# A change to a kernel

A Trainium2 kernel in Tile. Each change is traced through the code before it is run; then its result is given, and at the end why.

## The inputs

From the reference program:

~~~python
kernel_name = 'mk_seq_preln_d2_jaxref_r8_d3afc8'
~~~

The reference program's inputs, by name, type and shape:

~~~text
L0_attn_x: float32 [8, 512, 128]
L0_attn_wq: float32 [128, 16, 64]
L0_attn_bq: float32 [16, 64]
L0_attn_wk: float32 [128, 16, 64]
L0_attn_bk: float32 [16, 64]
L0_attn_wv: float32 [128, 16, 64]
L0_attn_bv: float32 [16, 64]
L0_attn_wo: float32 [16, 64, 128]
L0_attn_bo: float32 [128]
L0_ffn_w_gate: float32 [352, 128]
L0_ffn_w_up: float32 [352, 128]
L0_ffn_w_down: float32 [128, 352]
L1_attn_Wq: float32 [128, 16, 8]
L1_attn_Wk: float32 [128, 16, 8]
L1_attn_Wv: float32 [128, 16, 8]
L1_attn_Wout: float32 [16, 8, 128]
L1_ffn_norm_w: float32 [128]
L1_ffn_w1: float32 [512, 128]
L1_ffn_w3: float32 [512, 128]
L1_ffn_w2: float32 [128, 512]
L1_ffn_gate_w: float32 [8, 128]
L1_ffn_a1: float32 [8, 16, 128]
L1_ffn_b1: float32 [8, 512, 16]
L1_ffn_a3: float32 [8, 16, 128]
L1_ffn_b3: float32 [8, 512, 16]
L1_ffn_a2: float32 [8, 16, 512]
L1_ffn_b2: float32 [8, 128, 16]
~~~

## The kernel

This version passes the check below. Parts that the changes do not touch are left out, as marked.

~~~python
from contextlib import ExitStack
import concourse.bass as bass
import concourse.tile as tile
from concourse import mybir
from concourse._compat import with_exitstack
from concourse.bass import ts
from concourse.masks import make_identity
F32 = mybir.dt.float32
F32R = mybir.dt.float32r
BF16 = mybir.dt.bfloat16
U32 = mybir.dt.uint32
AF = mybir.ActivationFunctionType
ALU = mybir.AluOpType
AX = mybir.AxisListType
P = 128
NB = 8
S = 512
NT = S // P
D = 128
HD0 = 1024
NC0 = HD0 // P
FF = 352
FP = 384
NF0 = FP // P
H1 = 16
NG = 4
E = 8
R = 16
FM = 512
NFM = FM // P
VW = 10
NEG = -1.0e30
class View:
    def __init__(self, buf, shape, path=()):
        self.buf, self.shape, self.path = buf, tuple(shape), path
    def _new(self, shape, *step):
        return View(self.buf, shape, (*self.path, step))
    def __getitem__(self, key):
        keys = key if isinstance(key, tuple) else (key,)
        shape, at = [], 0
        for k in keys:
            n = self.shape[at]
            if isinstance(k, slice):
                shape.append(len(range(*k.indices(n))))
            elif not isinstance(k, int):
                shape.append(k.size)
            at += 1
        return self._new((*shape, *self.shape[at:]), "__getitem__", (key,), {})
    def rearrange(self, pattern, **sizes):
        left, right = pattern.split("->")
        asked, at = dict(sizes), 0
        for group in _groups(left):
            n, free = self.shape[at], []
            for name in group:
                if name in sizes:
                    n //= sizes[name]
                else:
                    free.append(name)
            for name in free:
                sizes[name] = n
            at += 1
        shape = []
        for group in _groups(right):
            n = 1
            for name in group:
                n *= sizes[name]
            shape.append(n)
        return self._new(shape, "rearrange", (pattern,), asked)
    def unsqueeze(self, d):
        return self._new((*self.shape[:d], 1, *self.shape[d:]), "unsqueeze", (d,), {})
    def to_broadcast(self, shape):
        return self._new(shape, "to_broadcast", (list(shape),), {})
    def bitcast(self, dtype):
        return self._new(self.shape, "bitcast", (dtype,), {})
    def real(self):
        v = self.buf.place
        for name, a, k in self.path:
            v = getattr(v, name)(*a, **k)
        return v
# ... lines 80 to 93 left out
    def __init__(self, tag=None, place=None):
        self.tag, self.place = tag, place
        self.writer, self.readers = None, []
        self.first, self.users = None, {}
class Step:
    def __init__(self, number, engine, lane):
        self.number, self.engine, self.rank, self.lane = number, engine, 0.0, lane
        self.calls, self.needs, self.takes, self.uses = [], {}, [], {}
        self.cost, self.slow, self.port, self.size = 0.0, 0.0, False, 0
        self.start = self.end = None
TWO_PORTS = ("tensor_tensor", "scalar_tensor_tensor", "tensor_scalar", "tensor_copy")
class Plan:
    HOP = {"tensor": 0.1, "gpsimd": 0.1, "vector": 0.1, "scalar": 0.1, "sync": 0.2}
    def __init__(self, nc):
        self.nc, self.steps, self.open = nc, [], None
        self.lane, self.tags, self.psum = None, {}, ()
        self.engines = {n: Engine(self, n) for n in (*self.HOP, "either")}
    def tag(self, name, places):
        self.tags[name] = list(places)
# ... lines 113 to 134 left out
    def fixed(self, place):
        return View(Buf(place=place), place.shape)
    def one_go(self):
        return OneGo(self)
    def together(self):
        return Together(self)
    def span(self, lane, low, high):
        return Span(self, lane, low, high)
    def add(self, engine, method, a, k):
        step = self.open
        if step is None:
# ... lines 146 to 164 left out
        elif engine in ("vector", "either") and method in TWO_PORTS:
# ... lines 166 to 175 left out
    def reads(self, step, buf):
        assert buf.writer is not None or buf.tag is None
        if buf.writer is not None and buf.writer is not step:
            step.needs[buf.writer] = True
        buf.readers.append(step)
        self.used(step, buf)
    def writes(self, step, buf):
        for s in (buf.writer, *buf.readers):
            if s is not None and s is not step:
                step.needs[s] = True
        buf.writer, buf.readers = step, []
        if buf.first is None and buf.tag is not None:
            buf.first = step
            step.takes.append(buf)
        self.used(step, buf)
    def used(self, step, buf):
        buf.users[step] = True
        step.uses[buf] = True
    def ordered(self):
        free = {tag: list(range(len(places))) for tag, places in self.tags.items()}
        slots = {}
        left = {s: len(s.needs) for s in self.steps}
        then = {s: [] for s in self.steps}
        for s in self.steps:
# ... lines 200 to 202 left out
        for s in self.steps:
            for b in s.uses:
                users[b] = len(b.users)
        ready_at = {s: 0.0 for s in self.steps}
        waiting = {e: [] for e in self.engines}
# ... lines 208 to 210 left out
        turns = {}
        for s in sorted(self.steps, key=lambda s: (s.rank, s.number), reverse=True):
            for b in s.takes:
                turns.setdefault((s.lane, b.tag), []).append(b)
# ... lines 215 to 217 left out
        ends = []
        now, done, order, stuck = 0.0, 0, [], False
        while done < len(self.steps):
            for e in self.HOP:
                while busy[e] <= now:
                    best, kept = None, set()
                    shared = waiting["either"] if e in ("vector", "gpsimd") else []
                    ready = [s for s in (*waiting[e], *shared) if ready_at[s] <= now]
                    for s in sorted(ready, key=lambda s: (s.rank, s.number)):
                        if s.port and port > now:
# ... lines 228 to 231 left out
                        if not all(
                            all(b in turns[s.lane, t][-len(bs) :] for b in bs)
                            for t, bs in asked.items()
                        ):
                            continue
                        if all(
                            (t not in kept or stuck) and len(free[t]) >= len(bs) for t, bs in asked.items()
                        ):
                            best = s
                            break
                        kept.update(asked)
                    if best is None:
                        break
                    s, stuck = best, False
                    waiting[s.engine].remove(s)
                    if s.engine == "either":
                        s.engine = e
                        s.cost = s.slow if e == "gpsimd" else s.cost
                    for b in s.takes:
                        slots[b] = free[b.tag].pop(0)
# ... lines 252 to 254 left out
                    if e == "sync":
                        moved = max(moved, s.end) + s.size / DMA_RATE
                        s.end = moved + 1.6
                    if s.port:
# ... lines 259 to 262 left out
                    for n in then[s]:
                        left[n] -= 1
                        hop = self.HOP[e] if n.engine != e or e == "sync" else 0.0
                        ready_at[n] = max(ready_at[n], s.end + hop)
                        if not left[n]:
                            waiting[n.engine].append(n)
            times = [t for t, _, _ in ends if t > now]
            times += [busy[e] for e in self.HOP if busy[e] > now]
            times += [port] if port > now else []
            times += [ready_at[s] for w in waiting.values() for s in w if ready_at[s] > now]
            if done < len(self.steps):
                assert times or not stuck, "no step can go on"
                stuck = not times
# ... lines 276 to 288 left out
    def issue(self):
        for s in self.ordered():
            for b in s.takes:
                b.place = self.tags[b.tag][self.slots[b]]
            e = getattr(self.nc, s.engine)
            for method, a, k in s.calls:
                if method is None:
                    continue
                a = [x.real() if isinstance(x, View) else x for x in a]
                k = {n: x.real() if isinstance(x, View) else x for n, x in k.items()}
                getattr(e, method)(*a, **k)
class OneGo:
    def __init__(self, plan):
        self.plan = plan
    def __enter__(self):
        p = self.plan
        assert p.open is None
        p.open = Step(len(p.steps), None, p.lane)
        p.steps.append(p.open)
    def __exit__(self, *_):
        self.plan.open = None
class Together:
    def __init__(self, plan):
        self.plan = plan
    def __enter__(self):
        self.first = len(self.plan.steps)
    def __exit__(self, *_):
        some = self.plan.steps[self.first :]
        for s in some[1:]:
            for n in s.needs:
                if n not in some:
                    some[0].needs[n] = True
class Span:
    def __init__(self, plan, lane, low, high):
        self.plan, self.lane, self.low, self.high = plan, lane, low, high
    def __enter__(self):
        self.plan.lane = self.lane
        self.first = len(self.plan.steps)
    def __exit__(self, *_):
        steps = self.plan.steps[self.first :]
        total, done = sum(s.cost for s in steps) or 1.0, 0.0
        for s in steps:
            s.rank = self.low + (self.high - self.low) * done / total
            done += s.cost
class Nc:
    def __init__(self, plan):
        for name, engine in plan.engines.items():
            setattr(self, name, engine)
class Engine:
    def __init__(self, plan, name):
        self.plan, self.name = plan, name
    def __getattr__(self, method):
        return lambda *a, **k: self.plan.add(self.name, method, a, k)
LAG = 1.0
DMA_RATE = 200e3
DENSE = 1.1
def _free(v):
    n = 1
    for s in v.shape[1:]:
        n *= s
    return n
def cost(engine, method, out, ins, a, k):
    n = _free(out)
    wide = max([n] + [_free(v) for v in ins])
    if engine == "tensor":
        if method == "transpose":
            return 0.12
        lhs, rhs = (list(a) + [k.get("lhsT"), k.get("rhs")])[1:3]
        rows, cols, n = lhs.shape[0], _free(lhs), _free(rhs)
        if BF16 in (getattr(lhs, "dtype", None), getattr(rhs, "dtype", None)):
            return 0.08
        if rows == 32:
            return 0.055 + n * 0.125e-3
        if rows <= 64:
            return 0.09 + n * 0.25e-3
        if n < 16:
            return 0.2
        if cols < 64:
            return 0.035 + n * 0.42e-3
        return DENSE * (0.04 + n * 1.66e-3)
    if engine == "vector":
        if method == "reciprocal":
            return 0.06 + n * 6.3e-3
        if method == "tensor_scalar":
            return 0.14 + n * 0.57e-3
        if method == "bn_stats":
            return 0.21
        return 0.12 + wide * 1.05e-3
    if engine == "scalar":
        at_each = [k.get(w) for w in ("bias", "scale")]
        return 0.13 + wide * 0.79e-3 + sum(
            t for v, t in zip(at_each, (0.05, 0.1)) if v is not None and not isinstance(v, float)
        )
    if engine == "gpsimd":
        if method == "affine_select":
            return 0.42
        if method == "memset":
            return 0.12
        if k.get("op") == ALU.pow or ALU.pow in a:
            return 1.15
        return 0.1 + n * 2.3e-3
    return 0.45
LANES = ("linear", "fp4", "attention", "routing")
SBUF = (
    ("x", [P, NT, D], 6, F32),
    *((f"st {lane}", [P, NT, 6], 1, F32) for lane in LANES),
    *((f"mv {lane}", [P, NT, 2], 2, F32) for lane in LANES),
    *((f"s4 {lane}", [P, NT], 10, F32) for lane in LANES),
    ("s1", [P, 1], 12, F32),
    ("xn", [P, NT, D], 1, F32),
    ("xnT", [P, S], 1, F32),
    ("kf", [P, S], 2, F32),
    ("qf", [P, S], 7, F32),
    ("z", [P, S], 3, F32),
    ("r", [P, S], 1, F32),
    ("y", [P, S], 2, F32),
    ("wk_o", [P, D], 5, F32),
    ("xf", [P, NT, D], 2, F32),
    ("xfT", [P, S], 1, F32),
    ("sc", [P, 44], 4, F32),
    ("qa", [P, 704], 2, F32),
    ("h", [P, 2, FF], 2, F32),
    ("hq", [P, 2, FP], 2, F32),
    ("hqT", [P, NF0, P], 2, F32),
    ("xa", [P, NT, D], 1, F32),
    ("xr", [P, NT, D], 1, F32),
    ("xaT", [P, S], 1, F32),
    ("qk", [P, 2, S], 2, F32R),
    ("on", [P, NT, D], 1, F32),
    ("oT", [P, NT, P], 2, F32),
    ("mx", [P, 4, NT], 2, F32),
    ("m2", [P, 4, 2, NT], 2, F32R),
    ("mr", [32, P], 2, F32R),
    ("rz", [P, NT * 4], 2, F32),
    ("pr", [P, 2, S], 4, F32),
    ("tT", [P, S], 1, F32),
    ("pb", [P, NT, E], 1, F32),
    ("mk", [P, 2, S], 1, BF16),
    ("top", [P, 2, NT], 1, F32),
    ("oh", [P, NT, E], 2, F32),
    ("ohr", [P, NT, E, R], 1, BF16),
# ... lines 430 to 465 left out
):
    dev = tc.nc
    plan = Plan(dev)
    PSUM = bass.MemoryType.PSUM
    const = ctx.enter_context(tc.tile_pool(name="const", bufs=1))
    sums = ctx.enter_context(tc.tile_pool(name="sums", bufs=1, space=PSUM))
    def places(name, shape, count, dtype=F32, pool=None):
        plan.tag(name, [
            (pool or const).tile(list(shape), dtype, name=f"{name}_{i}", tag=f"{name}_{i}")
            for i in range(count)
        ])
    plan.psum = ("pair", "mid", "ahead")
    places("pair", [P, 2, 512], 2, pool=sums)
    places("mid", [P, 512], 1, pool=sums)
    places("ahead", [P, 512], 3, pool=sums)
# ... lines 481 to 484 left out
    def load(name, src):
        t = plan.fixed(const.tile(list(src.shape), F32, name=name, tag=name))
        nc.sync.dma_start(t, src)
        return t
    def load_parts(name, src, n):
        return [
            load(f"{name}{i}", src[:, n * i : n * i + n]) for i in range(src.shape[1] // n)
        ]
    def load_x(b):
        t = plan.tile("x", [P, NT, D])
        nc.sync.dma_start(t, x[b].rearrange("(t p) d -> p t d", p=P))
        return t
    xs = {}
    with plan.span("loads", -3.0, -2.0):
        xs[0] = load_x(0)
        bqkv_sb = load("bqkv_sb", bqkv)
        wqkv = [], [], []
        wo_sb = []
        for i in range(4):
            cols = slice(256 * i, 256 * i + 256)
            for parts, name, w in zip(wqkv, "qkv", (wq, wk, wv)):
                parts.append(load(f"w{name}{i}", w[:, cols]))
# ... lines 507 to 510 left out
        ].rearrange("p (i c d) -> p i c d", i=3, c=NF0)
        dev.gpsimd.memset(wst[:, 0:2, 2, :], 0.0)
        dev.gpsimd.memset(wst[:, 2, 2, :], 0.0)
        wst = [plan.fixed(wst[:, i]) for i in range(3)]
        for i, w in enumerate((w_gate, w_up)):
            with plan.one_go():
                nc.sync.dma_start(wst[i][:, 0:2, :], w[0:256].rearrange("(c p) d -> p c d", p=P))
                nc.sync.dma_start(wst[i][0:96, 2, :], w[256:FF])
        nc.sync.dma_start(wst[2].rearrange("p c d -> p (c d)")[:, 0:FF], w_down)
        wide = plan.fixed(plan.tags["act"][0].rearrange("p i (h c) -> p i h c", c=32))
        with plan.one_go():
            for i, w in enumerate((aq, ak)):
                nc.sync.dma_start(wide[:, i], w.rearrange("d (h c) -> d h c", c=32))
        av_sb = load("av_sb", av)
# ... lines 525 to 537 left out
    aqk_sb = plan.fixed(const.tile([P, 2, H1, 8], F32, name="aqk_sb", tag="aqk_sb"))
    aq_sb, ak_sb = (aqk_sb[:, i].rearrange("p h c -> p (h c)") for i in range(2))
    ident = const.tile([P, P], F32, name="ident", tag="ident")
    make_identity(dev, ident)
    ident16 = const.tile([P, P], BF16, name="ident16", tag="ident16")
    dev.vector.tensor_copy(ident16, ident)
    mask_q = const.tile([P, P], BF16, name="mask_q", tag="mask_q")
    dev.gpsimd.memset(mask_q, 0.0)
    dev.gpsimd.affine_select(
        out=mask_q, in_=mask_q, pattern=[[-1, P]], compare_op=ALU.is_ge,
        fill=NEG, base=0, channel_multiplier=1,
    )
    neghalf = const.tile([P, NT], F32, name="neghalf", tag="neghalf")
    dev.gpsimd.memset(neghalf, -0.5)
    rank = const.tile([P, NT, E], F32, name="rank", tag="rank")
    for e in range(E):
        dev.gpsimd.memset(rank[:, :, e : e + 1], float(E - e))
    eps_sb = const.tile([P, 1], F32, name="eps_sb", tag="eps_sb")
    dev.gpsimd.memset(eps_sb, 1e-6)
    one_sb = const.tile([P, 1], F32, name="one_sb", tag="one_sb")
    dev.gpsimd.memset(one_sb, 1.0)
    vas = [const.tile([P, NT, H1, VW], F32, name=f"va{i}", tag=f"va{i}") for i in range(2)]
    for t in vas:
        dev.gpsimd.memset(t, 0.0)
        dev.gpsimd.memset(t[:, :, :, 8:9], 1.0)
    NKT = 4
    kTs = [const.tile([P, S], F32R, name=f"kT{i}", tag=f"kT{i}") for i in range(NKT)]
    qTs = [const.tile([P, S], F32R, name=f"qT{i}", tag=f"qT{i}") for i in range(NKT)]
    wT = const.tile([P, 3, NF0, P], F32, name="wT", tag="wT")
    vas = [plan.fixed(t) for t in vas]
    kTs = [plan.fixed(t) for t in kTs]
    qTs = [plan.fixed(t) for t in qTs]
    wT = plan.fixed(wT)
    memory = ctx.enter_context(tc.tile_pool(name="memory", bufs=1, space=bass.MemoryType.DRAM))
    stacks = [
        plan.fixed(memory.tile([2, 4, P, S], F32, name=f"stacks{i}", tag=f"stacks{i}"))
        for i in range(2)
    ]
    one_go, together, new = plan.one_go, plan.together, plan.tile
    def rsqrt_plus(src, eps):
        t = new(f"s4 {plan.lane}", [P, NT])
        nc.vector.tensor_scalar(t, src, eps, None, ALU.add)
        o = new(f"s4 {plan.lane}", [P, NT])
        nc.gpsimd.tensor_tensor(o, t, neghalf, ALU.pow)
        return o
    def ln_stats(xt):
        st = new(f"st {plan.lane}", [P, NT, 6])
        mv = new(f"mv {plan.lane}", [P, NT, 2])
        for t in range(NT):
            nc.vector.bn_stats(st[:, t, :], xt[:, t, :])
        for t in range(NT):
            nc.vector.bn_aggr(mv[:, t, :], st[:, t, :])
        return mv, rsqrt_plus(mv[:, :, 1], 1e-5)
    def ln_apply(dst, xt, mv, rstd):
        off = new(f"s4 {plan.lane}", [P, NT])
        nc.vector.scalar_tensor_tensor(off, mv[:, :, 0], -1.0, rstd, ALU.mult, ALU.mult)
        for t in range(NT):
            nc.scalar.activation(
                dst[:, t, :], xt[:, t, :], AF.Identity,
                bias=off[:, t : t + 1], scale=rstd[:, t : t + 1],
            )
    def transposed(src, n, tag):
        pt = new(tag, [P, 512])
        with one_go():
            for t in range(n):
                nc.tensor.transpose(pt[:, ts(t, P)], src[:, t, :], ident)
        return pt[:, 0 : n * P]
    def normed_T(xt, tag, xn_tag, xnT_tag):
        xn = new(xn_tag, [P, NT, D])
        ln_apply(xn, xt, *ln_stats(xt))
        xnT = new(xnT_tag, [P, S])
        nc.scalar.copy(xnT, transposed(xn, NT, tag))
        return xnT
    def swish(dst, gate, up):
        nc.scalar.activation(dst, gate, AF.Tanh, scale=0.5)
        nc.vector.scalar_tensor_tensor(dst, dst, 1.0, gate, ALU.add, ALU.mult)
        nc.vector.scalar_tensor_tensor(dst, dst, 0.5, up, ALU.mult, ALU.mult)
    def linear_attention(b):
        xnT = normed_T(xs[b], "ahead", "xn", "xnT")
        def elu(c, i, w, tag, **accum):
            pw = new("ahead", [P, S])
            nc.tensor.matmul(pw, w[c // 2][:, ts(c % 2, P)], xnT, start=True, stop=True)
            f = new(tag, [P, S])
            bias = bqkv_sb[:, i, c : c + 1]
            nc.scalar.activation(f, pw, AF.Relu, bias=bias)
            nc.scalar.activation(pw, pw, AF.Exp, bias=bias)
            nc.vector.scalar_tensor_tensor(f, pw, -1.0, f, ALU.add, ALU.min, **accum)
            return f
        def features(c):
            ks, kv, kb = (new("s1", [P, 1]) for _ in range(3))
            kf = elu(c, 1, wqkv[1], "kf", accum_out=ks)
            nc.vector.tensor_scalar(ks, ks, float(S), None, ALU.add)
            pw = new("ahead", [P, S])
            nc.tensor.matmul(
                pw, wqkv[2][c // 2][:, ts(c % 2, P)], xnT, start=True, stop=True
            )
            nc.vector.scalar_tensor_tensor(pw, kf, 1.0, pw, ALU.add, ALU.mult, accum_out=kv)
            nc.vector.tensor_scalar(
                kb, ks, bqkv_sb[:, 2, c : c + 1], kv, ALU.mult, ALU.add
            )
            qf = elu(c, 0, wqkv[0], "qf")
            nc.scalar.activation(qf, qf, AF.Identity, bias=one_sb)
            z = new("z", [P, S])
            nc.scalar.activation(z, qf, AF.Identity, bias=eps_sb, scale=ks)
            wk_o = new("wk_o", [P, D])
            nc.scalar.activation(wk_o, wo_sb[c // 2][:, c % 2, :], AF.Copy, scale=kb)
            return qf, z, wk_o
        def products(c):
            (q0, z0, w0), (q1, z1, w1) = features(c), features(c + 1)
            r = new("r", [P, S])
            nc.either.tensor_tensor(r, z0, z1, ALU.mult)
            nc.either.tensor_tensor(q0, q0, z1, ALU.mult)
            nc.either.tensor_tensor(q1, q1, z0, ALU.mult)
            for part in (slice(0, 256), slice(256, S)):
                nc.vector.reciprocal(r[:, part], r[:, part])
            nc.either.tensor_tensor(q0, q0, r, ALU.mult)
            nc.either.tensor_tensor(q1, q1, r, ALU.mult)
            return [(w0, q0), (w1, q1)]
        return [p for c in range(0, NC0, 2) for p in products(c)]
    def linear_out(b, pairs):
        y = new("y", [P, S])
        for half in range(2):
            po = new("ahead", [P, S])
            with together():
                for i, (wk_o, qz) in enumerate(pairs[4 * half : 4 * half + 4]):
                    nc.tensor.matmul(po, wk_o, qz, start=(i == 0), stop=(i == 3))
            if half == 0:
                nc.scalar.activation(y, po, AF.Identity, bias=bo_sb)
            else:
                nc.vector.tensor_tensor(y, po, y, ALU.add)
        g = new("y", [P, S])
        nc.scalar.activation(g, y, AF.Square)
        nc.vector.tensor_scalar(g, g, 0.044715, 1.0, ALU.mult, ALU.add)
        nc.either.tensor_tensor(g, g, y, ALU.mult)
        nc.scalar.activation(g, g, AF.Tanh, scale=0.7978845608028654)
        nc.vector.scalar_tensor_tensor(g, g, 1.0, y, ALU.add, ALU.mult)
        pt = transposed(g.rearrange("p (t d) -> p t d", t=NT), NT, "ahead")
        xf = xs[b].rearrange("p t d -> p (t d)")
        nc.vector.scalar_tensor_tensor(xf, pt, 0.5, xf, ALU.mult, ALU.add)
    def quantised(dst, src):
        rows = dst.shape[1]
        n = src.shape[1]
        nb = n // 16
# ... lines 681 to 684 left out
        m = new("qa", [P, n])
        nc.vector.tensor_reduce(sc, src3, AX.X, ALU.max, apply_absolute_value=True)
        nc.vector.tensor_scalar(sc, sc, 1.0 / 6.0, 1e-12, ALU.mult, ALU.max)
        nc.vector.reciprocal(rs, sc)
        nc.vector.tensor_scalar(rs, rs, 1.0 - 2.0 ** -24, None, ALU.mult)
        nc.either.tensor_tensor(
            a.rearrange("p (k i) -> p k i", i=16), src3,
            rs.unsqueeze(2).to_broadcast([P, nb, 16]), ALU.mult,
        )
        nc.vector.tensor_scalar(
            m.bitcast(U32), a.bitcast(U32), 0x7F800000, None, ALU.bitwise_and
        )
        nc.vector.tensor_scalar(m, m, 1.0, 1.5 * 2.0 ** 22, ALU.max, ALU.mult)
        nc.either.tensor_tensor(a, a, m, ALU.add)
        nc.either.tensor_tensor(a, a, m, ALU.subtract)
        nc.either.tensor_tensor(
            dst, a.rearrange("p (a k i) -> p a k i", a=rows, i=16),
            sc.rearrange("p (a k) -> p a k", a=rows).unsqueeze(3).to_broadcast(
                [P, rows, nb // rows, 16]
            ),
            ALU.mult,
        )
    def fp4_weights():
        for i in range(3):
            wqt = new("hq", [P, NF0, D])
            quantised(
                wqt.rearrange("p (w c) (k i) -> p w (c k) i", w=1, i=16),
                wst[i].rearrange("p c d -> p (c d)"),
            )
            nc.scalar.copy(
                wT[:, i].rearrange("p c m -> p (c m)"), transposed(wqt, NF0, "ahead")
            )
    def fp4_feed_forward(b):
# ... lines 718 to 725 left out
        for half in range(2):
            h = new("h", [P, 2, FF])
            for j in range(2):
                t = 2 * half + j
                pg2 = new("pair", [P, 2, 512])
                pgu = [pg2[:, i, 0:FF] for i in range(2)]
                with one_go():
                    for i in range(2):
                        nc.tensor.matmul(
                            pgu[i], xqT[:, ts(t, P)],
                            wT[:, i].rearrange("p c m -> p (c m)")[:, 0:FF],
                            start=True, stop=True,
                        )
                swish(h[:, j, :], *pgu)
            hq = new("hq", [P, 2, FP])
            nc.gpsimd.memset(hq[:, :, FF:FP], 0.0)
            quantised(
                hq[:, :, 0:FF].rearrange("p t (k i) -> p t k i", i=16),
# ... lines 744 to 746 left out
            for j in range(2):
                hqT = new("hqT", [P, NF0, P])
                nc.scalar.copy(
                    hqT.rearrange("p c m -> p (c m)"),
                    transposed(
                        hq[:, j, :].rearrange("p (c m) -> p c m", c=NF0), NF0, "ahead"
                    ),
                )
                hqTs.append(hqT)
            pd = new("ahead", [P, 2, D])
            with together():
                for j in range(2):
                    for c in range(NF0):
                        nc.tensor.matmul(
                            pd[:, j, :], hqTs[j][:, c, :], wT[:, 2, c, :],
                            start=(c == 0), stop=(c == NF0 - 1),
                        )
            some = xs[b][:, 2 * half : 2 * half + 2, :]
            nc.vector.tensor_tensor(some, pd, some, ALU.add)
    def projected(b):
        xnT = normed_T(xs[b], "ahead", "xa", "xaT")
        pqk = new("pair", [P, 2, S])
        nc.tensor.matmul(pqk[:, 0, :], aq_sb, xnT, start=True, stop=True)
        nc.tensor.matmul(pqk[:, 1, :], ak_sb, xnT, start=True, stop=True)
        upper, lower = new("qk", [P, 2, S]), new("qk", [P, 2, S])
        nc.scalar.copy(upper, pqk)
        nc.vector.tensor_tensor(lower, pqk, upper.bitcast(F32), ALU.subtract)
        pv = new("ahead", [P, S])
        with one_go():
            for t in range(NT):
                nc.tensor.matmul(
                    pv[:, ts(t, P)], xnT[:, ts(t, P)], av_sb, start=True, stop=True
                )
        nc.scalar.copy(
            vas[b % 2].rearrange("p t h c -> p (t h) c")[:, :, 0:8],
            pv.rearrange("p (k c) -> p k c", c=8),
        )
        for c in range(4):
            with one_go():
                for which, half in enumerate((c // 2, c % 2)):
                    nc.sync.dma_start(
                        stacks[b % 2][which, c], (upper, lower)[half].bitcast(F32)[:, which, :]
                    )
    def duo(ts_, n, i):
        return ts_[(2 * n + i) % NKT]
    def stack(i, h):
        return slice(64 * h + 32 * i, 64 * h + 32 * i + 32)
    def spread(n):
        rows = 32 * (n % NG)
        for i in range(2):
            with one_go():
                for h in range(2):
                    mine = slice(rows + 16 * i + 8 * h, rows + 16 * i + 8 * h + 8)
                    for which, dst in enumerate((qTs, kTs)):
                        nc.sync.dma_start(
                            duo(dst, n, i).bitcast(F32)[stack(i, h), :],
                            stacks[n // NG % 2][which, :, mine, :],
                        )
    def largest(n, t, mx):
        w = (t + 1) * P
        pscs = [new("pair", [P, 2, 512]) for _ in range(2)]
        with one_go():
            for i, psc in enumerate(pscs):
                for h in range(2):
                    rows = stack(i, h)
                    nc.tensor.matmul(
                        psc[:, h, 0:w], duo(qTs, n, i)[rows, ts(t, P)],
                        duo(kTs, n, i)[rows, 0:w], start=True, stop=False,
                    )
            for psc in pscs:
                for h in range(2):
                    nc.tensor.matmul(
                        psc[:, h, ts(t, P)], ident16, mask_q, start=False, stop=True
                    )
        for i, psc in enumerate(pscs):
            nc.vector.tensor_reduce(
                mx[:, 2 * i : 2 * i + 2, t], psc[:, :, 0:w], AX.X, ALU.max, negate=True
            )
    def to_queries(n, mx):
        m2 = new("m2", [P, 4, 2, NT])
        nc.vector.tensor_copy(m2[:, :, 0, :], mx)
        nc.vector.tensor_tensor(m2[:, :, 1, :], mx, m2.bitcast(F32)[:, :, 0, :], ALU.subtract)
        pt = new("ahead", [P, S])
        nc.tensor.transpose(
            pt[0:32, 0:P], m2.bitcast(F32).rearrange("p j k t -> p (j k t)"), ident
        )
        mr = new("mr", [32, P])
        nc.scalar.copy(mr, pt[0:32, 0:P])
        with one_go():
            for j in range(4):
                i, h = j // 2, j % 2
                row = 64 * h + 32 * (1 - i)
                nc.sync.dma_start(
                    duo(qTs, n, i).bitcast(F32)[row : row + 2, :],
                    mr.bitcast(F32)[8 * j : 8 * j + 8, :],
                )
    def scores(n, t, i):
        w = S - t * P
        psc = new("pair", [P, 2, 512])
        with one_go():
            for h in range(2):
                rows = slice(64 * h, 64 * h + (64 if i else 34))
                nc.tensor.matmul(
                    psc[:, h, 0:w], duo(kTs, n, i)[rows, ts(t, P)],
                    duo(qTs, n, i)[rows, t * P : S], start=True, stop=True,
                )
        pr = new("pr", [P, 2, S])
        nc.scalar.activation(pr[:, :, 0:w], psc[:, :, 0:w], AF.Exp, scale=8.0 ** -0.5)
        nc.gpsimd.affine_select(
            out=pr[:, :, 0:P], in_=pr[:, :, 0:P], pattern=[[0, 2], [1, P]],
            compare_op=ALU.is_ge, fill=0.0, base=0, channel_multiplier=-1,
        )
        return pr
    def group(n, on):
        b, g = n // NG, n % NG
        more = n + 1 < NG * NB
        if more:
            begin(n + 1)
            mx = new("mx", [P, 4, NT])
        po = new("mid", [P, S])
        for t in range(NT):
            if more:
                largest(n + 1, t, mx)
            prs = [scores(n, t, i) for i in range(2)]
            with one_go():
                for j in range(4):
                    nc.tensor.matmul(
                        po[32 * j : 32 * j + VW, t * P : S], vas[b % 2][:, t, 4 * g + j, :],
                        prs[j // 2][:, j % 2, 0 : S - t * P],
                        start=(t == 0), stop=(t == NT - 1),
                    )
        if more:
            to_queries(n + 1, mx)
        oT = new("oT", [P, NT, P])
        nc.scalar.copy(oT.rearrange("p t q -> p (t q)"), po)
        pt = transposed(oT, NT, "ahead").rearrange("p (k c) -> p k c", c=32)
        rz = new("rz", [P, NT * 4])
        nc.vector.reciprocal(rz, pt[:, :, 8])
        nc.vector.tensor_tensor(
            on.rearrange("p t (h c) -> p t h c", c=8)[:, :, 4 * g : 4 * g + 4, :],
            pt.rearrange("p (t j) c -> p t j c", t=NT)[:, :, :, 0:8],
            rz.rearrange("p (t j) -> p t j", t=NT).unsqueeze(3).to_broadcast([P, NT, 4, 8]),
            ALU.mult,
        )
    def to_model(b, on):
        onT = new("oT", [P, NT, P]).rearrange("p t q -> p (t q)")
        nc.scalar.copy(onT, transposed(on, NT, "ahead"))
        pa = new("ahead", [P, NT, D])
        with one_go():
            for t in range(NT):
                nc.tensor.matmul(
                    pa[:, t, :], onT[:, ts(t, P)], aout_sb, start=True, stop=True
                )
        nc.vector.tensor_tensor(xs[b], pa, xs[b], ALU.add)
    def begin(n):
        if n % NG == 0:
            projected(n // NG)
        spread(n)
    def causal_attention(b):
        on = new("on", [P, NT, D])
        for n in range(NG * b, NG * b + NG):
            group(n, on)
        to_model(b, on)
    def first_maxima():
        nc.gpsimd.tensor_copy(aqk_sb, wide[:, :, :, 0:8])
        finite = vas[0].rearrange("p t h c -> p (t h c)")[:, 0:S]
        for some, value in ((kTs, 1.0), (qTs[1::2], 0.0)):
            for t in some:
                nc.vector.tensor_scalar(t, finite, 0.0, value, ALU.mult, ALU.add)
        begin(0)
        mx = new("mx", [P, 4, NT])
        for t in range(NT):
            largest(0, t, mx)
        to_queries(0, mx)
    given = {}
    def routed(b):
        mv, rstd = ln_stats(xs[b])
        ms = new(f"s4 {plan.lane}", [P, NT])
        nc.vector.tensor_tensor(ms, rstd, rstd, ALU.mult)
        nc.vector.tensor_tensor(ms, ms, mv[:, :, 1], ALU.mult)
        rr = rsqrt_plus(ms, 1e-6)
        nc.vector.tensor_tensor(rr, rr, rstd, ALU.mult)
        nx = new("xr", [P, NT, D])
        ln_apply(nx, xs[b], mv, rr)
        tT = new("tT", [P, S])
        nc.scalar.activation(tT, transposed(nx, NT, "ahead"), AF.Copy, scale=nw_sb)
        pg = new("ahead", [P, NT, E])
        with one_go():
            for t in range(NT):
                nc.tensor.matmul(pg[:, t, :], tT[:, ts(t, P)], gw_sb, start=True, stop=True)
        def per_expert(v):
            return v.unsqueeze(2).to_broadcast([P, NT, E])
        def reduced(src, op):
            o = new(f"s4 {plan.lane}", [P, NT])
            nc.vector.tensor_reduce(o, src, AX.X, op)
            return o
        pb = new("pb", [P, NT, E])
        nc.vector.tensor_tensor(pb, pg, per_expert(reduced(pg, ALU.max)), ALU.subtract)
        nc.scalar.activation(pb, pb, AF.Exp)
        gs = reduced(pb, ALU.add)
        nc.vector.reciprocal(gs, gs)
        nc.vector.tensor_tensor(pb, pb, per_expert(gs), ALU.mult)
        mk = new("mk", [P, 2, S])
        top = new("top", [P, 2, NT])
        for k in range(2):
            nc.vector.tensor_reduce(top[:, k, :], pb, AX.X, ALU.max)
            oh = new("oh", [P, NT, E])
            nc.vector.tensor_tensor(oh, pb, per_expert(top[:, k, :]), ALU.is_equal)
            nc.vector.tensor_tensor(oh, oh, rank, ALU.mult)
            nc.vector.tensor_tensor(oh, oh, per_expert(reduced(oh, ALU.max)), ALU.is_equal)
            if k == 0:
                nc.vector.scalar_tensor_tensor(pb, oh, -2.0, pb, ALU.mult, ALU.add)
            ohr = new("ohr", [P, NT, E, R])
            nc.vector.tensor_copy(ohr, oh.unsqueeze(3).to_broadcast([P, NT, E, R]))
            pm = new("ahead", [P, S])
            with one_go():
                for t in range(NT):
                    nc.tensor.matmul(
                        pm[:, ts(t, P)], ohr[:, t].rearrange("p e r -> p (e r)"), ident16,
                        start=True, stop=True,
                    )
            nc.scalar.copy(mk[:, k, :], pm)
        ws = new(f"s4 {plan.lane}", [P, NT])
        nc.vector.tensor_tensor(ws, top[:, 0, :], top[:, 1, :], ALU.add)
        nc.vector.reciprocal(ws, ws)
        nc.vector.tensor_tensor(top, top, ws.unsqueeze(1).to_broadcast([P, 2, NT]), ALU.mult)
        tw = new("tw", [P, 2, S])
        for k in range(2):
            ptw = new("ahead", [P, S])
            with one_go():
                for t in range(NT):
                    nc.tensor.transpose(
                        ptw[:, ts(t, P)], top[:, k, t : t + 1].to_broadcast([P, P]), ident
                    )
            nc.scalar.copy(tw[:, k, :], ptw)
        given[b] = (tT, mk, tw)
    def experts(b):
# ... lines 984 to 986 left out
        nc.vector.tensor_tensor(dm, mk[:, 1, :], mk[:, 0, :], ALU.subtract)
        for i, a in enumerate((a1_sb, a3_sb)):
            pu = new("ahead", [P, S])
            nc.tensor.matmul(pu, a, tT, start=True, stop=True)
            for k, m in enumerate((mk[:, 0, :], dm)):
                nc.vector.scalar_tensor_tensor(um[:, k, i, :], pu, 2.0, m, ALU.mult, ALU.mult)
        up = ((w1_sb, b1_sb), (w3_sb, b3_sb))
        acts = []
        for f in range(NFM):
            cols = ts(f, P)
            acts.append(new("act", [P, 2, S]))
            ph = [new("ahead", [P, 512]) for _ in range(2)]
            for k in range(2):
                with together():
                    for i, (w, bb) in enumerate(up):
                        if k == 0:
                            nc.tensor.matmul(ph[i], w[:, cols], tT, start=True, stop=False)
                        nc.tensor.matmul(
                            ph[i], bb[:, cols], um[:, k, i, :], start=False, stop=True,
                            skip_group_check=k == 1,
                        )
# ... lines 1008 to 1011 left out
        for k in range(2):
            pa = new("ahead", [P, S])
            with together():
                for f in range(NFM):
                    nc.tensor.matmul(
                        pa, a2_sb[:, f, :], acts[f][:, k, :], start=(f == 0), stop=(f == NFM - 1)
                    )
# ... lines 1019 to 1021 left out
        for a in (*acts, am):
            nc.either.tensor_tensor(a[:, 0, :], a[:, 0, :], a[:, 1, :], ALU.add)
        for half in range(2):
            po = new("ahead", [P, 2, D])
            with together():
                for j in range(2):
                    cols = ts(2 * half + j, P)
                    for f in range(NFM):
                        nc.tensor.matmul(
                            po[:, j, :], acts[f][:, 0, cols], w2_sb[:, f, :],
                            start=(f == 0), stop=False,
                        )
                    nc.tensor.matmul(po[:, j, :], am[:, 0, cols], b2_sb, start=False, stop=True)
            some = xs[b][:, 2 * half : 2 * half + 2, :]
            nc.vector.tensor_tensor(some, po, some, ALU.add)
        nc.sync.dma_start(out[b].rearrange("(t p) d -> p t d", p=P), xs[b])
    def stage(lane, low, high, what, *args):
        with plan.span(lane, low, high):
            return what(*args)
    for b in range(NB):
# ... lines 1042 to 1058 left out
    stage("experts", last + 1.3 + LAG, last + 2.0 + LAG, experts, last)
    with tc.manual_schedule():
        plan.issue()
def _laid_out(v):
    import numpy as np
    v = {k: np.asarray(a) for k, a in v.items()}
    def heads(w):
        z = np.zeros((D, H1, 32), w.dtype)
        z[:, :, :8] = w
        return z.reshape(D, H1 * 32)
    bias = np.stack([v[f"L0_attn_b{c}"].reshape(NC0, P).T for c in "qkv"], axis=1)
    ones = np.zeros((P, 1), np.float32)
    ones[8::32] = 1.0
    return [
# ... lines 1073 to 1081 left out
        v["L0_ffn_w_down"],
        heads(v["L1_attn_Wq"]),
        heads(v["L1_attn_Wk"]),
        v["L1_attn_Wv"].reshape(D, D),
        v["L1_attn_Wout"].reshape(D, D),
# ... lines 1087 to 1099 left out
def kernel(**inputs):
    import concourse.bacc as bacc
    import numpy as np
    from concourse.bass_utils import run_bass_kernel_spmd
    nc = bacc.Bacc("TRN2", target_bir_lowering=False, num_devices=1)
    arrays, args = {}, []
    for i, a in enumerate(_laid_out(inputs)):
        a = np.ascontiguousarray(a)
        arrays[f"in_{i}"] = a
        args.append(
            nc.dram_tensor(f"in_{i}", a.shape, mybir.dt.from_np(a.dtype), kind="ExternalInput").ap()
        )
    args.append(nc.dram_tensor("out_0", (NB, S, D), F32, kind="ExternalOutput").ap())
# ... lines 1113 to 1116 left out
~~~

## The check

Each version is built for the chip and then run in the instruction-level simulator with its race detector on. The run must end, and the outputs must be finite and agree with the reference within bounds. A version can fail by a data race, a semaphore race, a deadlock, NaN or inf, wrong values, a read of memory that it has not written, or a refusal by the build. The simulator fills memory that was never written with NaN and refuses most reads of bytes that still belong to an earlier tile. Tile gives a tile its slot at its first write; tiles of one tag take their slots in the order in which the code first writes them, while other ready work may be reordered; a deadlock over slots is found when the kernel is built.

## Change 1, to the kernel above

~~~diff
--- before.py
+++ after.py
@@ -381,7 +381,7 @@
         )
     if engine == "gpsimd":
         if method == "affine_select":
-            return 0.42
+            return 0.12 + n * 1.2e-3
         if method == "memset":
             return 0.12
         if k.get("op") == ALU.pow or ALU.pow in a:
@@ -804,6 +804,34 @@
                         )
     def largest(n, t, mx):
         w = (t + 1) * P
+        if w <= 256:
+            psc = new("pair", [P, 2, 512])
+            with one_go():
+                for i in range(2):
+                    for h in range(2):
+                        rows = stack(i, h)
+                        nc.tensor.matmul(
+                            psc[:, h, w * i : w * i + w], duo(qTs, n, i)[rows, ts(t, P)],
+                            duo(kTs, n, i)[rows, 0:w], start=True, stop=False,
+                        )
+                    if i == 0:
+                        nc.tensor.matmul(
+                            psc[:, 0, ts(t, P)], ident16, mask_q, start=False, stop=True
+                        )
+                nc.tensor.matmul(
+                    psc[:, 0, w + t * P : 2 * w], ident16, mask_q, start=False, stop=True
+                )
+                both = psc[:, 1, 0 : 2 * w].rearrange("p (i k) -> p i k", i=2)
+                nc.tensor.matmul(
+                    both[:, :, ts(t, P)], ident16,
+                    mask_q.unsqueeze(1).to_broadcast([P, 2, P]), start=False, stop=True,
+                )
+            nc.vector.tensor_reduce(
+                mx[:, :, t].rearrange("p (i h) -> p h i", i=2),
+                psc[:, :, 0 : 2 * w].rearrange("p h (i k) -> p h i k", i=2),
+                AX.X, ALU.max, negate=True,
+            )
+            return
         pscs = [new("pair", [P, 2, 512]) for _ in range(2)]
         with one_go():
             for i, psc in enumerate(pscs):
@@ -840,23 +868,34 @@
                     duo(qTs, n, i).bitcast(F32)[row : row + 2, :],
                     mr.bitcast(F32)[8 * j : 8 * j + 8, :],
                 )
-    def scores(n, t, i):
+    def scores(n, t):
         w = S - t * P
-        psc = new("pair", [P, 2, 512])
-        with one_go():
-            for h in range(2):
-                rows = slice(64 * h, 64 * h + (64 if i else 34))
-                nc.tensor.matmul(
-                    psc[:, h, 0:w], duo(kTs, n, i)[rows, ts(t, P)],
-                    duo(qTs, n, i)[rows, t * P : S], start=True, stop=True,
-                )
-        pr = new("pr", [P, 2, S])
-        nc.scalar.activation(pr[:, :, 0:w], psc[:, :, 0:w], AF.Exp, scale=8.0 ** -0.5)
-        nc.gpsimd.affine_select(
-            out=pr[:, :, 0:P], in_=pr[:, :, 0:P], pattern=[[0, 2], [1, P]],
-            compare_op=ALU.is_ge, fill=0.0, base=0, channel_multiplier=-1,
-        )
-        return pr
+        heads = {}
+        for some in ((0, 1),) if w <= 256 else ((0,), (1,)):
+            k = len(some)
+            psc = new("pair", [P, 2, 512])
+            with one_go():
+                for at, i in enumerate(some):
+                    for h in range(2):
+                        rows = slice(64 * h, 64 * h + (64 if i else 34))
+                        nc.tensor.matmul(
+                            psc[:, h, w * at : w * at + w], duo(kTs, n, i)[rows, ts(t, P)],
+                            duo(qTs, n, i)[rows, t * P : S], start=True, stop=True,
+                        )
+            pr = new("pr", [P, 2, k, w])
+            nc.scalar.activation(
+                pr.rearrange("p h k w -> p h (k w)"), psc[:, :, 0 : k * w], AF.Exp,
+                scale=8.0 ** -0.5,
+            )
+            first = pr.rearrange("p h k w -> p (h k) w")[:, :, 0:P]
+            nc.gpsimd.affine_select(
+                out=first, in_=first, pattern=[[0, 2 * k], [1, P]],
+                compare_op=ALU.is_ge, fill=0.0, base=0, channel_multiplier=-1,
+            )
+            for at, i in enumerate(some):
+                for h in range(2):
+                    heads[2 * i + h] = pr[:, h, at, :]
+        return heads
     def group(n, on):
         b, g = n // NG, n % NG
         more = n + 1 < NG * NB
@@ -867,12 +906,12 @@
         for t in range(NT):
             if more:
                 largest(n + 1, t, mx)
-            prs = [scores(n, t, i) for i in range(2)]
+            prs = scores(n, t)
             with one_go():
                 for j in range(4):
                     nc.tensor.matmul(
                         po[32 * j : 32 * j + VW, t * P : S], vas[b % 2][:, t, 4 * g + j, :],
-                        prs[j // 2][:, j % 2, 0 : S - t * P],
+                        prs[j],
                         start=(t == 0), stop=(t == NT - 1),
                     )
         if more:
~~~

### Trace

1. The hunks, in order.
- `cost`: the estimate for `affine_select` becomes `0.12 + n * 1.2e-3`. It touches only the planner's ordering.
- `largest`: for `w <= 256` (t = 0, 1) one "pair" tile (two banks, one per h) holds both i at columns `w * i`. Three mask matmuls are placed differently for h = 0 and h = 1, and one `tensor_reduce` writes `mx[:, :, t]`.
- `scores`: for `w <= 256` (t = 2, 3) one "pair" tile holds both i. `pr` becomes `[P, 2, k, w]`, with one `activation`, one `affine_select` and a dict of heads.
- `group`: it calls `scores(n, t)` once and uses `prs[j]` as the moving operand.

2. `cost` hunk. `n = _free(out)` is defined before the branch. Step costs and ranks move, and the dependencies in `reads` and `writes` stay. `ordered` is partly left out; no more "pair" and "pr" tiles are taken per step than before, so no new slot pressure appears in the printed lines.

3. Matmul order in `largest`, t = 0 (w = 128). Partitions are 0..127 throughout.
- a: bank h0, columns 0:128, rows 0:32, start.
- b: bank h1, columns 0:128, rows 64:96, start.
- c: mask into h0, columns 0:128, no start.
- d: h0, columns 128:256, rows 32:64, start.
- e: h1, columns 128:256, rows 96:128, start.
- f: mask into h0, `w + t * P : 2 * w` = 128:256.
- g: mask into h1, `both[:, :, ts(0, P)]` = columns 0:128 and 128:256.
For t = 1 (w = 256) the order is the same. The scores go to 0:256 and 256:512, c goes to 128:256, f to 384:512, and g to 128:256 and 384:512. All lie within the 512 columns of a bank.

4. Written-bits in bank h0. The Trainium skill, "PSUM — Partial Sum Buffer", states that a start matmul clears the bits of the whole bank over the quadrants written, and that a matmul without start adds where the bit is set and overwrites where it is clear. Step a sets the bits on 0:w, and c adds the mask. Step d clears the bank and sets w:2w, and the data of i = 0 stays. Step f adds onto set bits. Bank h0 holds masked scores for both i, closed by `if i == 0:` placing c before d.

5. Written-bits in bank h1. Is the i = 0 mask applied before the second start? Step b sets 0:w. Step e, `start=True`, clears the whole bank and sets only w:2w. Step g then writes both diagonal blocks with `start=False`. The i = 1 block has its bits set, so the mask adds. The i = 0 block (0:128 at t = 0, 128:256 at t = 1) has its bits clear, so the scores are overwritten by `ident16.T @ mask_q` = `mask_q`. No line masks h1, i = 0 before e.

6. What the overwritten block holds. `mask_q` keeps 0 where partition minus column is at least 0 and holds `NEG` elsewhere. The maximum over that block is 0 for every row, since the diagonal is always kept. The reduce writes `mx` index `(i h)` = 2i + h, so the affected entry is head j = 1 of each group.
- t = 0: the stored value is −0, so no shift is applied to queries 0..127.
- t = 1: the stored value is −max(0, max of scores over keys 0..127), and keys 128..q are left out.
- t = 2, 3: the old path runs and the maxima are exact.

7. Where that value goes. `to_queries` splits `mx` into two parts and moves them to rows `64 * h + 32 * (1 - i)` of the q tile. The `kTs` rows there hold 1.0 from `first_maxima`, so `scores` computes score − max per query. The shift is the same for every key of a query. The numerator and the denominator (`vas[..., 8]` = 1.0, `rz = 1 / pt[:, :, 8]`) both carry the factor exp(−shift·8^−0.5), which cancels. A wrong maximum is therefore harmless unless the exponent leaves the fp32 range. That happens above about 88.7, a raw score gap near 251.

8. How large are the scores? `setup_inputs` is not printed, and the `_laid_out` lines for the weights show no scaling. The printed code gives indirect evidence. It splits q and k into `upper` and `lower` parts and stacks four cross products, splits the maximum into two parts, and computes an exact causal maximum per query. That care fits scores of large magnitude. With a normalised input of 128 elements and unit-variance weights, q and k elements have a spread near 11. A raw score over 8 elements then has a spread near 360, or about 128 after the scale. Exponents above 88.7 would be common among 128 queries × 32 groups. `Exp` then gives inf in kept entries of `pr`, `po` receives inf, `rz` becomes 0, and inf × 0 gives NaN in `on`. Query 0 has a single key, so a very negative score underflows to 0 and `rz` becomes inf. With weights scaled down by the fan-in, none of this is reached and the result is right.

9. Row tiles sharing a bank. The same page warns that TensorE writes from different row tiles into one bank × quadrant collide. Before the change each bank in `largest` saw one 32-row tile and a full-height mask matmul. In h0, a (rows 0:32) and d (rows 32:64) have the 128-row matmul c between them, which explains the early c. In h1, b (rows 64:96) and e (rows 96:128) also have c between them in issue order, and c occupies all row groups. Whether the race detector counts c as a separation, the Trainium skill does not say, so a bank conflict stays possible but unshown. In `scores`, both writes to bank h start at row `64 * h`, which is the same row position.

10. `scores` indices. For t = 0 and 1, w = 512 and 384 with k = 1. For t = 2, w = 256 with columns 0:256 and 256:512. For t = 3, w = 128 with columns 0:256. Every matmul is start-and-stop, so the second start clears bits only and nothing adds afterwards. The activation reads `0 : k * w`, all of it written. `pr` needs 1024, 768, 1024 and 512 elements, within the tag's `[P, 2, S]`. `tile` is left out, so how it forms a 4-D view is not shown; other tags already take differing shapes, such as `new("hq", [P, NF0, D])`.

11. Mask and heads. `first` is `[P, 2k, 128]`, and the pattern `[[0, 2 * k], [1, P]]` keeps column ≥ partition in each block. `heads[2 * i + h]` matches the old `prs[j // 2][:, j % 2]`, and its width w matches `po[..., t * P : S]`.

12. Operands. Step g has a strided 3-D PSUM output in one bank and a stride-0 bf16 moving operand of 256 columns. `mask_q` is a real tile, so `unsqueeze` is the builder's own method. The reduce reads one PSUM input `[P, 2, 2, w]`, fully written by a, b, d and e. A refusal of g or of its group flags is possible, but no printed line shows one.

13. Weighing. By the written bits, the overwrite in step 5 does not depend on the schedule; it comes first in `first_maxima` at `largest(0, 0, mx)`. Its effect depends on the input scale. The shift cancels, so finite wrong values are unlikely. The design evidence in step 8 favours large scores. A bank conflict (step 9) and a refusal (step 12) rank below, being only possible. The forecast is inf from `Exp` for head 1, then NaN in the output.

Verdict before the run: it produces NaN or inf (chance of passing: 30 in 100).

### Result

The version failed with a data race.

~~~text
PsumBankConflict: PSUM bank conflict (core 0): PE WRITE(pair_1_62) and the earlier PE WRITE(pair_1_62) both use PSUM bank 2, partitions 0-31, and nothing orders them: the earlier instruction is PE instruction #200 and engine PE is only synchronized with PE instructions through #196. PSUM collision: two Tensor Engine matmuls from different row tiles (stationary operands at SBUF partitions 0 and 32, tiling mode 32x128) write the same PSUM bank quadrant (partitions 0-127 and 0-127) without ordering. The PE array runs different row tiles of one tiling mode concurrently; on trn2 this is NRT error 1004 (PSUM_COLLISION) at 4 or more fp32 columns per matmul and silently wrong sums at 1-2 columns.
Prior Instruction I-1230 :  PE Matmult wait:S[DMAHW4_49]>=112 out=[dt.float32@pair_1_62_set:[[1024, 128], [1, 128]]] in=[dt.float32r@kT0_276_set:[[512, 32], [1, 128]], dt.float32r@qT0_280_set:[[512, 32], [1, 128]]] start_tensor_calc=True stop_tensor_calc=False tile_size=(32, 128) tile_position=(0, 0) 
Current Instruction I-1233 :  PE Matmult wait:S[DMAHW0_49]>=128 out=[dt.float32@pair_1_62_set+128:[[1024, 128], [1, 128]]] in=[dt.float32r@kT1_277_set+16384:[[512, 32], [1, 128]], dt.float32r@qT1_281_set+16384:[[512, 32], [1, 128]]] start_tensor_calc=True stop_tensor_calc=False tile_size=(32, 128) tile_position=(32, 0) 
~~~

## Trying a fix

The message names step a (I-1230, `kT0`/`qT0`, row 0) and step d (I-1233, `kT1`/`qT1`, offset 16384 = 32 × 512, row 32). Both write bank 2 of `pair_1_62`. Synchronization through #196 does not reach #200; mask c, between them, orders nothing for the detector, contrary to step 9. The new `psc[:, h, w * i : w * i + w]` puts both `stack(i, h)` row tiles in one bank; b and e (rows 64, 96) repeat it. The cure tried here is one 32-row tile in each bank, besides the full-height masks. With four row tiles and two banks, both i must share rows `64 * h`. `kTs` already holds 1.0 in every row, so the maxima can sit at `64 * h + 32`. Step 5 also holds: e clears the bits of b's unmasked block. Each i must be masked before the next start.

~~~diff
--- before.py
+++ after.py
@@ -791,5 +791,5 @@
         return ts_[(2 * n + i) % NKT]
     def stack(i, h):
-        return slice(64 * h + 32 * i, 64 * h + 32 * i + 32)
+        return slice(64 * h, 64 * h + 32)
     def spread(n):
         rows = 32 * (n % NG)
@@ -815,16 +815,9 @@
                             duo(kTs, n, i)[rows, 0:w], start=True, stop=False,
                         )
-                    if i == 0:
+                    for h in range(2):
                         nc.tensor.matmul(
-                            psc[:, 0, ts(t, P)], ident16, mask_q, start=False, stop=True
+                            psc[:, h, w * i + t * P : w * i + w], ident16, mask_q,
+                            start=False, stop=True,
                         )
-                nc.tensor.matmul(
-                    psc[:, 0, w + t * P : 2 * w], ident16, mask_q, start=False, stop=True
-                )
-                both = psc[:, 1, 0 : 2 * w].rearrange("p (i k) -> p i k", i=2)
-                nc.tensor.matmul(
-                    both[:, :, ts(t, P)], ident16,
-                    mask_q.unsqueeze(1).to_broadcast([P, 2, P]), start=False, stop=True,
-                )
             nc.vector.tensor_reduce(
                 mx[:, :, t].rearrange("p (i h) -> p h i", i=2),
@@ -864,5 +857,5 @@
             for j in range(4):
                 i, h = j // 2, j % 2
-                row = 64 * h + 32 * (1 - i)
+                row = 64 * h + 32
                 nc.sync.dma_start(
                     duo(qTs, n, i).bitcast(F32)[row : row + 2, :],
@@ -878,5 +871,5 @@
                 for at, i in enumerate(some):
                     for h in range(2):
-                        rows = slice(64 * h, 64 * h + (64 if i else 34))
+                        rows = slice(64 * h, 64 * h + 34)
                         nc.tensor.matmul(
                             psc[:, h, w * at : w * at + w], duo(kTs, n, i)[rows, ts(t, P)],
~~~

Bank h of a "pair" tile now sees 32-row tiles at row `64 * h` only, besides the full-height matmuls that the passing kernel also used. Both i are masked before another start clears bits. `scores` reads 32 data rows and two maximum rows, all written. No tile or space is added. At t = 1 the i = 0 mask writes only the last 128 of 256 columns before the next start, which a group check might refuse. Chance of passing: 80 in 100.

The patched version passed the check.

The run confirms no conflict, group refusal or wrong value; it was not run on a chip. The patch cures the fault, giving up the i = 0/i = 1 row-tile overlap at every t, and h1's joint mask (3 masks become 4). The written-bits mend was not tested alone. "must share" is too strong: synchronisation also works. "contrary to step 9" is too strong: step 9 left open whether c separates the pair. "every row" holds only before `spread`. "32-row tiles ... only" omits `scores`' 34 rows.

## Why change 1 failed

The rule is in the message and in the Trainium skill, "PSUM — Partial Sum Buffer": different row tiles of one tiling mode must not write one bank × quadrant without synchronisation. Before the change `pscs` gave each i its own tile, so in `largest` a bank met one 32-row tile besides the full-height masks. On a chip, 128 columns per matmul would give error 1004 if the writes overlap (not run).

The trace in hindsight. Step 9 named the exact pair, "a (rows 0:32) and d (rows 32:64)", then left it as "possible but unshown". Its remark that the separation "explains the early c" is unsupported; step 4 already explains c by the written-bits. The page cited there demands software synchronisation between row tiles, and the printed branch holds only issue order. Step 13 should have ranked this first: the pair is issued at `largest(0, 0, mx)`, before any `Exp` in `scores`. Step 8's "unit-variance weights" was a guess.

The second fault, step 5's overwrite in h1 after the second `start=True`, follows from the same page, but its effect was not run. The patched version lacks it: each i is masked in both banks before the next start clears the bits. The counts in steps 3 and 10 hold on recount.

To carry over. When a change packs two matmul outputs into one PSUM bank and they share a 32-partition quadrant, compare the start partitions of their stationary operands. If they are different row tiles of one tiling mode, issue order, even with a full-height matmul between, is not to be counted as ordering.
